# A change to a kernel

A Trainium2 kernel in Tile for eight cores. Each change is traced through the code before it is run; then its result is given, and at the end why.

## The inputs

From the reference program:

~~~python
kernel_name = 'mk_adj_resnorm_d4_adj_r2_f84c0d'
~~~

The reference program's inputs, by name, type and shape, before any split over the cores:

~~~text
x: bfloat16 [4096, 128]
adj: bfloat16 [4096, 4096]
L0_gnn_w_global: bfloat16 [1]
L0_gnn_w_local: bfloat16 [4096]
L0_gnn_W_agg: bfloat16 [128, 128]
L1_gnn_H_v: bfloat16 [128, 1]
L2_gnn_W1: bfloat16 [128, 16]
L2_gnn_W2: bfloat16 [16, 128, 128]
L2_gnn_b: bfloat16 [16, 128]
L3_gnn_W: bfloat16 [128, 128]
L3_gnn_b: bfloat16 [128]
~~~

## The kernel

This version passes the check below. Lines that stand in the diff are not repeated here, as marked.

~~~python
import concourse.bass as bass
from concourse import mybir
from concourse.masks import make_identity
AF = mybir.ActivationFunctionType
OP = mybir.AluOpType
AX = mybir.AxisListType
# ... lines 7 to 20 stand in the diff
def kernel(tc, ins, outs):
    nc = tc.nc
    pid = nc.sync.partition_id()
    with tc.sbuf_pool(name="const", bufs=1) as cp, tc.sbuf_pool(name="work", bufs=1) as wk, \
            tc.psum_pool(name="psum", bufs=1) as pp:
        with tc.manual_schedule():
            body(tc, nc, pid, ins, outs, cp, wk, pp)
def body(tc, nc, pid, ins, outs, cp, wk, pp):
    x, adj, out = ins["x"], ins["adj"], outs[0]
    act, dve, pool, pe, sp = nc.scalar, nc.vector, nc.gpsimd, nc.tensor, nc.sync
    A = cp.tile([128, 8, 4, 512], BF, name="A")
    AT = cp.tile([128, 32, 512], BF, name="AT")
    MK = cp.tile([128, 2, 32, 256], BF, name="MK")
# ... lines 34 to 50 stand in the diff
    b2 = cp.tile([16, 128], BF, name="b2")
    w3 = cp.tile([128, 128], BF, name="w3")
    hb = cp.tile([128, 128], BF, name="hb")
# ... lines 54 to 63 stand in the diff
        for h in range(2):
            eng = act if h and r == 0 else sp
            eng.dma_start(out=A[:, r, 2 * h:2 * h + 2, c0:c1], in_=ar[:, h, :, 512 * r + c0:512 * r + c1])
    def load_x(u0, u1):
# ... lines 68 to 93 stand in the diff
    sp.dma_start(out=b3[:], in_=ins["L3_gnn_b"][:].partition_broadcast(128))
    sp.dma_start(out=w2[:], in_=ins["L2_gnn_W2"].rearrange("k c f -> c k f"))
# ... lines 96 to 101 stand in the diff
    dve.memset(ZE[:, 0, 0:2], 0.0)
    dve.memset(ones[:], 1.0)
# ... lines 104 to 196 stand in the diff
            mv = wk.tile([128, n, 2], F32, name=name + "mv")
            rs = wk.tile([128, n], F32, name=name + "rs")
            nm = wk.tile([128, n], F32, name=name + "nm")
            for i, b in enumerate(bs):
                dve.bn_stats(st[:, i], y[:, b])
            for i in range(n):
                dve.bn_aggr(mv[:, i], st[:, i])
            return mv, rs, nm
        def ln_rstd(mv, rs):
            act.activation(rs[:], mv[:, :, 1], AF.Ln, bias=epst[:, 0:1])
            act.activation(rs[:], rs[:], AF.Exp, scale=-0.5)
        def ln_shift(mv, rs, nm):
            dve.scalar_tensor_tensor(nm[:], mv[:, :, 0], -1.0, rs[:], OP.mult, OP.mult)
        def ln_apply(dst, y, bs, rs, nm, engines):
            for i, b in enumerate(bs):
                e = engines[i]
                if e == "a":
                    act.activation(dst(b), y[:, b], AF.Identity, scale=rs[:, i:i + 1], bias=nm[:, i:i + 1])
# ... lines 215 to 243 stand in the diff
        x3f = x1f
        ob = wk.tile([128, 4, 128], BF, name="ob")
        y2 = wk.tile([128, 4, 128], F32, name="y2")
        y3 = y4 = y2
        rec = wk.tile([128, 4], F32, name="rec")
        nT = wk.tile([16, 512], BF, name="nT")
        x2T = wk.tile([128, 512], BF, name="x2T")
        yb = wk.tile([128, 512], BF, name="yb")
        base3 = wk.tile([128, 4, 128], F32, name="base3")
        rsum = wk.tile([128, 4], F32, name="rsum")
        okq = wk.tile([128, 2, 2], BF, name="okq")
# ... lines 255 to 293 stand in the diff
                pe.matmul(ck[:], lhsT=ones_b[:], rhs=okq[:, h, q:q + 1],
                          start=(h == 0 and q == 0), stop=(h == 1 and q == 1), skip_group_check=True)
        def residual1(h):
            for q in range(2):
# ... lines 298 to 314 stand in the diff
            nb = spreads[h, g] = bank(4 + g % 3, [128, 4, 256], BF, "nb")
            for i in range(4):
                for q in range(2):
# ... lines 318 to 395 stand in the diff
                mrow = fb.tile([128, 4], F32, name="mrow")
                dgt = fb.tile([128, 128], F32, name="dgt")
                rm = fb.tile([128, 4], F32, name="rm")
                ef = fb.tile([128, 4, 128], BF, name="ef")
                eT = fb.tile([128, 4, 128], BF, name="eT")
                xs32 = xs[:].rearrange("p u q f -> p (u q f)").bitcast(F32)
                acc = xs32[:, 0:516].rearrange("p (b f) -> p b f", b=4)
                zf = xs32[:, 516:1028].rearrange("p (b f) -> p b f", b=4)
                pen = xs32[:, 1028:1540].rearrange("p (b f) -> p b f", b=4)
                sP = bank(4, [128, 128], F32, "sP")
                tP = bank(5, [128, 4, 128], BF, "tP")
# ... lines 407 to 413 stand in the diff
                    for i in range(4):
                        dve.tensor_tensor(zf[:, i], a[:, i], sP[:], OP.mult)
                    dve.tensor_tensor(zf, zf, pen, OP.add)
                dve.memset(mrow[:], -1e38)
                dve.memset(acc, 0.0)
                with tc.For_i(0, 8, 1) as r:
                    for b in range(4):
                        true_logits(r, b)
                        dve.tensor_reduce(rm[:], zf, AX.X, OP.max)
                        dve.tensor_tensor(mrow[:], mrow[:], rm[:], OP.max)
                dve.tensor_scalar(mrow[:], mrow[:], -1.0, None, OP.mult)
                with tc.For_i(0, 8, 1) as r:
                    for b in range(4):
                        true_logits(r, b)
                        for i in range(4):
                            act.activation(ef[:, i], zf[:, i], AF.Exp, bias=mrow[:, i:i + 1])
                            pe.transpose(tP[:, i], ef[:, i], idb[:])
                        dve.tensor_copy(eT[:], tP[:])
                        xv = x1_all[:, b // 2, bass.ds(r, 1), b % 2, :].rearrange("p r f -> p (r f)")
                        for i in range(4):
                            pe.matmul(oP[i // 2][:, i % 2, 0:129], lhsT=eT[:, i], rhs=xv,
                                      start=(i % 2 == 0), stop=True, skip_group_check=True)
                        for h in range(2):
                            dve.tensor_tensor(acc[:, 2 * h:2 * h + 2], acc[:, 2 * h:2 * h + 2], oP[h][:, :, 0:129], OP.add)
                dve.tensor_scalar(mrow[:], acc[:, :, 128], 1e-30, None, OP.max)
# ... lines 439 to 449 stand in the diff
                for g in range(4):
                    spread(0, g)
                    scale_x(0, g)
# ... lines 453 to 459 stand in the diff
        acc2 = [bank(h, [128, 2, 256], F32, f"acc{h}") for h in range(2)]
        def node_bias(h):
            for q in range(2):
# ... lines 463 to 542 stand in the diff
            sp.dma_start(out=outr[h], in_=o_all[:, h])
~~~

## The check

Each version is built for the chip and then run in the instruction-level simulator with its race detector on. The run must end, and the outputs must be finite and agree with the reference within bounds. A version can fail by a data race, a semaphore race, a deadlock, NaN or inf, wrong values, a read of memory that it has not written, or a refusal by the build. The simulator fills memory that was never written with NaN and refuses most reads of bytes that still belong to an earlier tile. Tile gives a tile its slot at its first write; tiles of one tag take their slots in the order in which the code first writes them, while other ready work may be reordered; a deadlock over slots is found when the kernel is built.

## Change 1, to the kernel above

~~~diff
--- before.py
+++ after.py
@@ -7,14 +7,13 @@
 ET = mybir.EngineType
 BF = mybir.dt.bfloat16
 F32 = mybir.dt.float32
-U16 = mybir.dt.uint16
 I32 = mybir.dt.int32
 EPS = 1e-5
 RING = ("core_a", "core_b", "hbm")
 SUM_LO, SUM_HI = 0.007, 8000.0
 POOL_MUL = ((0, 1, 2), (0, 1, 2))
 DVE_MUL = ((), (3, 4))
-SPLIT_Z = (6, 7)
+SPLIT_Z = (0, 1, 2, 3, 4)
 GATHER = "R p q f -> S p R q f"
 def input_shard_spec():
     return {"adj": (RING, None), "L0_gnn_w_local": (RING,)}
@@ -34,17 +33,16 @@
     ZE = cp.tile([128, 2, 32, 256], BF, name="ZE")
     xs = cp.tile([128, 16, 2, 128], BF, name="xs")
     xo = cp.tile([128, 4, 128], BF, name="xo")
-    sc_all = cp.tile([128, 8, 4], F32, name="sc_all")
+    sc_all = cp.tile([128, 2, 8, 2], F32, name="sc_all")
     x1_all = cp.tile([128, 2, 8, 2, 129], BF, name="x1_all")
     z_all = cp.tile([128, 2, 8, 2, 129], BF, name="z_all")
     def as_rows(t):
         return t[:].rearrange("p h r q f -> p (h r q f)")[:, 0:4096].rearrange(
             "p (h r q f) -> p h r q f", h=2, r=8, q=2)
     x3_all, o_all = as_rows(x1_all), as_rows(z_all)
-    scr = ZE[:, 1].rearrange("p t i -> p (t i)")
-    scf32 = scr.bitcast(F32)
-    base = scf32[:, 0:512].rearrange("p (b f) -> p b f", b=4)
-    sB = scf32[:, 512:1024]
+    scf32 = ZE[:, 1].rearrange("p t i -> p (t i)").bitcast(F32)
+    base = scf32[:, 2048:2560].rearrange("p (b f) -> p b f", b=4)
+    sB = scf32[:, 2560:3072]
     wagg = cp.tile([128, 128], BF, name="wagg")
     w1 = cp.tile([128, 16], BF, name="w1")
     w2 = cp.tile([128, 16, 128], BF, name="w2")
@@ -54,10 +52,12 @@
     b3 = cp.tile([128, 128], BF, name="b3")
     wl = cp.tile([128, 4], BF, name="wl")
     wg = cp.tile([128, 1], BF, name="wg")
-    wlB = cp.tile([128, 512], BF, name="wlB")
     def bank(i, shape, dt, name):
         return pp.tile(shape, dt, name=name, tag=f"b{i}")
-    act.preload_act_table_set("natural_log_exp_and_others")
+    def blocks(h):
+        return (2 * h, 2 * h + 1)
+    def cols(h):
+        return slice(256 * h, 256 * h + 256)
     xr = x.rearrange("(u p q) f -> p u q f", u=16, q=2)
     ar = adj.rearrange("(h p q) j -> p h q j", h=2, q=2)
     def load_a(r, c0=0, c1=512):
@@ -68,26 +68,25 @@
         sp.dma_start(out=xs[:, u0:u1], in_=xr[:, u0:u1])
     load_a(0, 0, 256)
     load_a(0, 256, 512)
-    load_x(0, 2)
+    act.preload_act_table_set("natural_log_exp_and_others")
     load_a(1)
-    load_x(2, 4)
+    load_x(0, 4)
     sp.dma_start(out=wl[:].rearrange("p (h q) -> p h q", h=2),
                  in_=ins["L0_gnn_w_local"].rearrange("(h p q) -> p h q", h=2, q=2))
     sp.dma_start(out=wg[:], in_=ins["L0_gnn_w_global"][:].partition_broadcast(128))
-    sp.dma_start(out=wlB[:], in_=ins["L0_gnn_w_local"][:].partition_broadcast(128))
     load_a(2)
     load_x(4, 8)
     load_a(3)
     load_x(8, 12)
     load_a(4)
     load_x(12, 16)
+    load_a(5)
+    load_a(6)
+    load_a(7)
     sp.dma_start(out=xo[:].rearrange("p (h q) f -> p h q f", h=2),
                  in_=x[bass.ds(pid * 512, 512), :].rearrange("(h p q) f -> p h q f", h=2, q=2))
-    load_a(5)
     sp.dma_start(out=wagg[:], in_=ins["L0_gnn_W_agg"][:, :])
     sp.dma_start(out=hb[:], in_=ins["L1_gnn_H_v"][:, :].rearrange("f o -> (o f)").partition_broadcast(128))
-    load_a(6)
-    load_a(7)
     sp.dma_start(out=w3[:], in_=ins["L3_gnn_W"][:, :])
     sp.dma_start(out=w1[:], in_=ins["L2_gnn_W1"][:, :])
     sp.dma_start(out=b2[:], in_=ins["L2_gnn_b"][:, :])
@@ -96,6 +95,7 @@
     idb = cp.tile([128, 128], BF, name="idb")
     idf = cp.tile([128, 128], F32, name="idf")
     ones = cp.tile([128, 128], F32, name="ones")
+    ones_b = cp.tile([128, 1], BF, name="ones_b")
     epst = cp.tile([128, 1], F32, name="epst")
     x1b = wk.tile([128, 4, 129], BF, name="x1b")
     zb = wk.tile([128, 4, 129], BF, name="zb")
@@ -104,93 +104,19 @@
     dve.memset(epst[:], EPS)
     make_identity(nc, idb[:])
     make_identity(nc, idf[:])
+    pool.memset(ones_b[:], 1.0)
     pool.memset(x1b[:, :, 128:129], 1.0)
     pool.memset(zb[:, :, 128:129], 1.0)
     warm = bank(1, [128, 512], F32, "warm")
     for i in range(5):
         pe.matmul(warm[:], lhsT=ZE[:, 0, 0, 0:128], rhs=ZE[:, 0, 0:2, :].rearrange("p t i -> p (t i)"), start=True, stop=True)
-    with tc.collective(replica_groups=[list(range(8))], sems=9,
+    with tc.collective(replica_groups=[list(range(8))], sems=10,
                        shared_outs=[sc_all[:], x1_all[:], z_all[:]]) as cc:
         sems = iter(cc.sems)
         def send(dst, src, pat=GATHER):
             sem = next(sems)
             inc = cc.remote_dma_broadcast_einops(dst, src, remote_sem=sem, repeat=pat)
             return lambda: cc.wait_inc(sem, inc, acquire=[dst])
-        sg = wk.tile([128, 5], F32, name="sg")
-        s = wk.tile([128, 4], F32, name="s")
-        s2 = wk.tile([128, 4], F32, name="s2")
-        hc = wk.tile([128, 128], F32, name="hc")
-        hm = wk.tile([128, 1], F32, name="hm")
-        gb = wk.tile([128, 512], BF, name="gb")
-        w3T = wk.tile([128, 128], BF, name="w3T")
-        y = wk.tile([128, 4, 128], F32, name="y")
-        g = bank(0, [128, 512], F32, "g")
-        def transposes(u):
-            p = bank(4 + u % 4, [128, 2, 4, 128], BF, "tp")
-            for q in range(2):
-                for b in range(4):
-                    pe.transpose(p[:, q, b, :], A[:, u // 2, b, 256 * (u % 2) + q:256 * (u % 2) + 256:2], idb[:])
-            dst = AT[:, 2 * u:2 * u + 2, :].rearrange("p k (b i) -> p k b i", b=4)
-            if u < 15:
-                act.copy(dst, p[:])
-            else:
-                act.copy(dst[:, 0], p[:, 0])
-                dve.tensor_copy(dst[:, 1], p[:, 1])
-        def layer0(u):
-            for q in range(2):
-                pe.matmul(g[:], lhsT=xs[:, u, q, :], rhs=AT[:, 2 * u + q, :],
-                          start=(u == 0 and q == 0), stop=(u == 15 and q == 1))
-        def mask(r):
-            for h in range(2):
-                mk, at = MK[:, h, 4 * r:4 * r + 4], AT[:, 4 * r:4 * r + 4, 256 * h:256 * h + 256]
-                if r in POOL_MUL[h] + DVE_MUL[h]:
-                    dve.tensor_scalar(mk, at, 0.0, None, OP.not_equal)
-                else:
-                    dve.tensor_scalar(mk, at, 0.0, -1.0, OP.is_equal, OP.mult)
-        def sigmoids(step):
-            if step == 0:
-                dve.tensor_scalar(sg[:, 0:4], wl[:], -1.0, 87.0, OP.mult, OP.min)
-                dve.tensor_scalar(sg[:, 4:5], wg[:], -1.0, 87.0, OP.mult, OP.min)
-                dve.tensor_scalar(sB.rearrange("p (h q i) -> p h q i", h=2, q=2),
-                                  wlB[:].rearrange("p (h i q) -> p h q i", h=2, q=2), -1.0, 87.0, OP.mult, OP.min)
-            elif step == 1:
-                act.activation(sg[:], sg[:], AF.Exp)
-                act.activation(sB, sB, AF.Exp)
-            else:
-                dve.tensor_scalar(sg[:], sg[:], 1.0, None, OP.add)
-                dve.reciprocal(sg[:], sg[:])
-                dve.tensor_scalar(s[:], sg[:, 0:4], sg[:, 4:5], None, OP.mult)
-                dve.tensor_scalar(s2[:], s[:], -1.0, 2.0, OP.mult, OP.add)
-                dve.tensor_scalar(sB, sB, 1.0, None, OP.add)
-                dve.reciprocal(sB, sB)
-                dve.tensor_scalar(sB, sB, sg[:, 4:5], None, OP.mult)
-        for u in range(16):
-            r = u // 2
-            transposes(u)
-            if u >= 2:
-                layer0(u - 2)
-            if u % 2 == 0 and r >= 1:
-                mask(r - 1)
-            if u in (5, 7, 9):
-                sigmoids((u - 5) // 2)
-            if u == 13:
-                dve.tensor_reduce(hm[:], hb[:], AX.X, OP.add)
-                dve.tensor_scalar(hm[:], hm[:], 1.0 / 128, None, OP.mult)
-                dve.tensor_scalar(hc[:], hb[:], hm[:, 0:1], None, OP.subtract)
-                for b in range(4):
-                    pool.tensor_scalar(base[:, b], xo[:, b], s2[:, b:b + 1], 0.0, OP.mult, OP.add)
-        layer0(14)
-        layer0(15)
-        pa = [bank(1 + h, [128, 2, 128], F32, f"pa{h}") for h in range(2)]
-        for h in range(2):
-            cols = slice(256 * h, 256 * h + 256)
-            dve.tensor_tensor(gb[:, cols], g[:, cols], sB[:, cols], OP.mult)
-            for q in range(2):
-                b = 2 * h + q
-                pe.matmul(pa[h][:, q], lhsT=gb[:, b * 128:(b + 1) * 128], rhs=wagg[:],
-                          start=(q == 0), stop=True, skip_group_check=True)
-        for h in range(2):
-            dve.scalar_tensor_tensor(y[:, 2 * h:2 * h + 2], pa[h][:], 0.0, base[:, 2 * h:2 * h + 2], OP.max, OP.add)
         def ln_stats(y, bs, name):
             n = len(bs)
             st = wk.tile([128, n, 6], F32, name=name + "st")
@@ -215,29 +141,127 @@
                 else:
                     eng = dve if e == "v" else pool
                     eng.tensor_scalar(dst(b), y[:, b], rs[:, i:i + 1], nm[:, i:i + 1], OP.mult, OP.add)
+        sg = wk.tile([128, 5], F32, name="sg")
+        s = wk.tile([128, 4], F32, name="s")
+        s2 = wk.tile([128, 4], F32, name="s2")
+        hc = wk.tile([128, 128], F32, name="hc")
+        hm = wk.tile([128, 1], F32, name="hm")
+        gb = wk.tile([128, 512], BF, name="gb")
+        w3T = wk.tile([128, 128], BF, name="w3T")
+        y = wk.tile([128, 4, 128], F32, name="y")
+        g_ps = bank(0, [128, 512], F32, "g_ps")
+        def slots(u):
+            t = 16 * (u % 2) + 2 * (u // 2)
+            return slice(t, t + 2)
+        def transposes(u):
+            p = bank(4 + u % 4, [128, 2, 4, 128], BF, "tp")
+            for q in range(2):
+                for b in range(4):
+                    pe.transpose(p[:, q, b, :], A[:, u // 2, b, 256 * (u % 2) + q:256 * (u % 2) + 256:2], idb[:])
+            dst = AT[:, slots(u)].rearrange("p k (b i) -> p k b i", b=4)
+            if u < 15:
+                act.copy(dst, p[:])
+            else:
+                act.copy(dst[:, 0], p[:, 0])
+                dve.tensor_copy(dst[:, 1], p[:, 1])
+        def layer0(u):
+            for q in range(2):
+                pe.matmul(g_ps[:], lhsT=xs[:, u, q, :], rhs=AT[:, slots(u)][:, q, :],
+                          start=(u == 0 and q == 0), stop=(u == 15 and q == 1))
+        def mask(u):
+            grp = slots(u).start // 4
+            for h in range(2):
+                mk, at = MK[:, h, slots(u)], AT[:, slots(u), cols(h)]
+                if grp in POOL_MUL[h] + DVE_MUL[h]:
+                    dve.tensor_scalar(mk, at, 0.0, None, OP.not_equal)
+                else:
+                    dve.tensor_scalar(mk, at, 0.0, -1.0, OP.is_equal, OP.mult)
+        for u in range(16):
+            transposes(u)
+            if u >= 2:
+                layer0(u - 2)
+            if 2 <= u <= 14:
+                mask(u - 2)
+            if u == 5:
+                dve.tensor_scalar(sg[:, 0:4], wl[:], -1.0, 87.0, OP.mult, OP.min)
+                dve.tensor_scalar(sg[:, 4:5], wg[:], -1.0, 87.0, OP.mult, OP.min)
+            if u == 7:
+                act.activation(sg[:], sg[:], AF.Exp)
+            if u == 8:
+                dve.tensor_scalar(sg[:], sg[:], 1.0, None, OP.add)
+                dve.reciprocal(sg[:], sg[:])
+                dve.tensor_scalar(s[:], sg[:, 0:4], sg[:, 4:5], None, OP.mult)
+                dve.tensor_scalar(s2[:], s[:], -1.0, 2.0, OP.mult, OP.add)
+            if u == 10:
+                ps = bank(1, [128, 512], F32, "ps")
+                for b in range(4):
+                    pe.transpose(ps[:, 128 * b:128 * b + 128], s[:, b:b + 1].to_broadcast([128, 128]), idf[:])
+            if u == 11:
+                act.copy(sB, ps[:])
+        for b in range(4):
+            pool.tensor_scalar(base[:, b], xo[:, b], s2[:, b:b + 1], 0.0, OP.mult, OP.add)
+        dve.tensor_reduce(hm[:], hb[:], AX.X, OP.add)
+        dve.tensor_scalar(hm[:], hm[:], 1.0 / 128, None, OP.mult)
+        dve.tensor_scalar(hc[:], hb[:], hm[:, 0:1], None, OP.subtract)
+        layer0(14)
+        layer0(15)
         x1f = wk.tile([128, 4, 128], F32, name="x1f")
         sco = wk.tile([128, 4], F32, name="sco")
         junk = wk.tile([128, 4, 128], BF, name="junk")
         sraw = wk.tile([128, 4], F32, name="sraw")
-        ball = (0, 1, 2, 3)
-        mv0, rs0, nm0 = ln_stats(y, ball, "l0")
-        ln_rstd(mv0, rs0)
-        for b in range(4):
-            dve.tensor_tensor_reduce(junk[:, b], y[:, b], hc[:], 1.0, 0.0, OP.mult, OP.add, sraw[:, b:b + 1])
-        dve.tensor_tensor(sco[:], sraw[:], rs0[:], OP.mult)
-        w_sc = send(sc_all[:], sco[:], "R p b -> S p R b")
-        ln_shift(mv0, rs0, nm0)
-        ln_apply(lambda b: x1b[:, b, 0:128], y, ball, rs0, nm0, "vava")
-        w_x1 = [send(x1_all[:, h], x1b[:, 2 * h:2 * h + 2]) for h in range(2)]
-        mask(7)
-        for i, b in enumerate(ball):
-            pool.tensor_scalar(x1f[:, b], y[:, b], rs0[:, i:i + 1], nm0[:, i:i + 1], OP.mult, OP.add)
-        w_sc()
+        pa = [bank(1 + h, [128, 2, 128], F32, f"pa{h}") for h in range(2)]
+        scf = sc_all[:].rearrange("p h r q -> p (h r q)")
+        def gate(h):
+            dve.tensor_tensor(gb[:, cols(h)], g_ps[:, cols(h)], sB[:, cols(h)], OP.mult)
+            for q in range(2):
+                b = 2 * h + q
+                pe.matmul(pa[h][:, q], lhsT=gb[:, b * 128:(b + 1) * 128], rhs=wagg[:],
+                          start=(q == 0), stop=True, skip_group_check=True)
+        def stats0(h):
+            dve.scalar_tensor_tensor(y[:, 2 * h:2 * h + 2], pa[h][:], 0.0, base[:, 2 * h:2 * h + 2], OP.max, OP.add)
+            return ln_stats(y, blocks(h), f"l0{h}")
+        def scores(h, mv, rs):
+            ln_rstd(mv, rs)
+            for b in blocks(h):
+                dve.tensor_tensor_reduce(junk[:, b], y[:, b], hc[:], 1.0, 0.0, OP.mult, OP.add, sraw[:, b:b + 1])
+            dve.tensor_tensor(sco[:, 2 * h:2 * h + 2], sraw[:, 2 * h:2 * h + 2], rs[:], OP.mult)
+            return send(sc_all[:, h], sco[:, 2 * h:2 * h + 2], "R p q -> S p R q")
+        def rows1(h, mv, rs, nm):
+            ln_shift(mv, rs, nm)
+            ln_apply(lambda b: x1b[:, b, 0:128], y, blocks(h), rs, nm, "va")
+            return send(x1_all[:, h], x1b[:, 2 * h:2 * h + 2])
+        def logits(h, g):
+            for t in range(4 * g, 4 * g + 4):
+                at = AT[:, t].rearrange("p (h i) -> p h i", h=2)
+                if g in SPLIT_Z:
+                    dve.tensor_scalar(ZE[:, h, t], at[:, h], scf[:, t:t + 1], 60.0, OP.mult, OP.min)
+                elif h == 0:
+                    dve.tensor_scalar(ZE[:, :, t], at, scf[:, t:t + 1], 60.0, OP.mult, OP.min)
+        def exps(h, g):
+            ze = ZE[:, h, 4 * g:4 * g + 4]
+            act.activation(ze, ze, AF.Exp)
+        def mul_mask(eng, h, g):
+            ze = ZE[:, h, 4 * g:4 * g + 4]
+            eng.tensor_tensor(ze, ze, MK[:, h, 4 * g:4 * g + 4], OP.mult)
+        gate(0)
+        gate(1)
+        ln0 = stats0(0)
+        w_sc = [scores(0, *ln0[:2])]
+        w_x1 = [rows1(0, *ln0)]
+        ln1 = stats0(1)
+        w_sc[0]()
+        w_sc.append(scores(1, *ln1[:2]))
+        logits(0, 0)
+        exps(0, 0)
+        w_x1.append(rows1(1, *ln1))
+        w_sc[1]()
         for w in w_x1:
             w()
         tw = bank(3, [128, 128], BF, "tw")
         pe.transpose(tw[:], w3[:], idb[:])
         act.copy(w3T[:], tw[:])
+        for h, ln in enumerate((ln0, ln1)):
+            ln_apply(lambda b: x1f[:, b], y, blocks(h), ln[1], ln[2], "pp")
         x2b = wk.tile([128, 4, 128], BF, name="x2b")
         x2f = wk.tile([128, 4, 128], F32, name="x2f")
         x3b = wk.tile([128, 4, 128], BF, name="x3b")
@@ -255,39 +279,23 @@
         oki = wk.tile([1, 1], I32, name="oki")
         u_sb = wk.tile([128, 4, 4, 256], BF, name="u_sb")
         node = wk.tile([128, 2, 16], BF, name="node")
-        scf = sc_all[:].rearrange("p r b -> p (r b)")
+        x1v = x1_all[:].rearrange("p h r q f -> p (h r q) f")
+        zv = z_all[:].rearrange("p h r q f -> p (h r q) f")
+        x3v = x3_all.rearrange("p h r q f -> p (h r q) f")
         num = [bank(h, [128, 2, 256], F32, f"num{h}") for h in range(2)]
-        def logits(h, r):
-            for t in range(4 * r, 4 * r + 4):
-                at = AT[:, t].rearrange("p (h i) -> p h i", h=2)
-                if r in SPLIT_Z:
-                    dve.tensor_scalar(ZE[:, h, t], at[:, h], scf[:, t:t + 1], 60.0, OP.mult, OP.min)
-                elif h == 0:
-                    dve.tensor_scalar(ZE[:, :, t], at, scf[:, t:t + 1], 60.0, OP.mult, OP.min)
-        def exps(h, r):
-            ze = ZE[:, h, 4 * r:4 * r + 4]
-            act.activation(ze, ze, AF.Exp)
-        def mul_mask(eng, h, r):
-            ze = ZE[:, h, 4 * r:4 * r + 4]
-            eng.tensor_tensor(ze, ze, MK[:, h, 4 * r:4 * r + 4], OP.mult)
         started = set()
-        def attend(src, h, rs_, stop=False):
-            for r in rs_:
-                for b in range(4):
+        def attend(src, h, gs, stop=False):
+            for g in gs:
+                for t in range(4 * g, 4 * g + 4):
                     for q in range(2):
-                        pe.matmul(num[h][:, q, 0:129], lhsT=src[:, h, 4 * r + b, 128 * q:128 * q + 128],
-                                  rhs=x1_all[:, b // 2, r, b % 2, :],
-                                  start=(h not in started), stop=(stop and r == rs_[-1] and b == 3), skip_group_check=True)
+                        pe.matmul(num[h][:, q, 0:129], lhsT=src[:, h, t, 128 * q:128 * q + 128], rhs=x1v[:, t, :],
+                                  start=(h not in started), stop=(stop and g == gs[-1] and t % 4 == 3), skip_group_check=True)
                         started.add(h)
-        def half(h):
-            return (2 * h, 2 * h + 1), slice(256 * h, 256 * h + 256)
-        ones_b = wk.tile([128, 1], BF, name="ones_b")
-        pool.memset(ones_b[:], 1.0)
         def row_sums(h):
             rc, sm = rec[:, 2 * h:2 * h + 2], num[h][:, :, 128]
             dve.tensor_scalar(rc, sm, 1e-30, None, OP.max)
+            dve.tensor_scalar(okq[:, h], sm, SUM_LO, None, OP.is_ge)
             dve.reciprocal(rc, rc)
-            dve.tensor_scalar(okq[:, h], sm, SUM_LO, None, OP.is_ge)
             dve.scalar_tensor_tensor(okq[:, h], sm, SUM_HI, okq[:, h], OP.is_le, OP.mult)
         def count_ok(h):
             for q in range(2):
@@ -298,17 +306,15 @@
                 b = 2 * h + q
                 dve.scalar_tensor_tensor(y2[:, b], num[h][:, q, 0:128], rec[:, b:b + 1], x1f[:, b], OP.mult, OP.add)
         def x2_t(h):
-            _, cols = half(h)
             tp = bank(3, [128, 256], BF, "tp2")
             for q in range(2):
                 pe.transpose(tp[:, q * 128:(q + 1) * 128], x2b[:, 2 * h + q], idb[:])
-            dve.tensor_copy(x2T[:, cols], tp[:])
+            dve.tensor_copy(x2T[:, cols(h)], tp[:])
         def nodes(h):
-            _, cols = half(h)
             nd = bank(3, [128, 2, 16], F32, "nd")
             for q in range(2):
-                pe.matmul(nd[:, q], lhsT=x2T[:, 256 * h + 128 * q:256 * h + 128 * q + 128], rhs=w1[:],
-                          start=(q == 0), stop=True, skip_group_check=True)
+                c = 256 * h + 128 * q
+                pe.matmul(nd[:, q], lhsT=x2T[:, c:c + 128], rhs=w1[:], start=(q == 0), stop=True, skip_group_check=True)
             dve.tensor_copy(node[:], nd[:])
         spreads = {}
         def spread(h, g):
@@ -318,78 +324,80 @@
                     pe.transpose(nb[:, i, q * 128:(q + 1) * 128],
                                  node[:, q, 4 * g + i:4 * g + i + 1].to_broadcast([128, 128]), idb[:])
         def scale_x(h, g):
-            _, cols = half(h)
-            dve.tensor_tensor(u_sb[:, g], spreads[h, g][:], x2T[:, cols].unsqueeze(1).to_broadcast([128, 4, 256]), OP.mult)
+            dve.tensor_tensor(u_sb[:, g], spreads[h, g][:], x2T[:, cols(h)].unsqueeze(1).to_broadcast([128, 4, 256]), OP.mult)
         def contract(h, g, zp):
             for i in range(4):
                 for q in range(2):
                     pe.matmul(zp[:, q], lhsT=u_sb[:, g, i, q * 128:(q + 1) * 128], rhs=w2[:, 4 * g + i],
                               start=(g == 0 and i == 0 and q == 0), stop=(g == 3 and i == 3), skip_group_check=True)
         def node_n(h):
-            _, cols = half(h)
             np_ = bank(3, [16, 256], F32, "np")
-            pe.matmul(np_[:], lhsT=w1[:], rhs=x2T[:, cols], start=True, stop=True)
-            act.copy(nT[:, cols], np_[:])
-        for r in range(8):
-            if r >= 3:
-                attend(MK, 0, [r])
-        for r in range(8):
-            logits(0, r)
-            exps(0, r)
-        for r in POOL_MUL[0]:
-            mul_mask(pool, 0, r)
-        attend(ZE, 0, [3, 0, 4, 5, 1, 6, 2, 7], stop=True)
+            pe.matmul(np_[:], lhsT=w1[:], rhs=x2T[:, cols(h)], start=True, stop=True)
+            act.copy(nT[:, cols(h)], np_[:])
+        attend(MK, 0, [4, 5, 6])
+        for g in range(1, 8):
+            logits(0, g)
+            exps(0, g)
+            if g in (1, 2, 3):
+                mask(12 + g)
+        for g in POOL_MUL[0]:
+            mul_mask(pool, 0, g)
+        attend(MK, 0, [3])
+        attend(ZE, 0, [0, 3])
+        attend(MK, 0, [7])
+        attend(ZE, 0, [4, 1, 5, 6, 2, 7], stop=True)
+        for g in range(3):
+            logits(1, g)
         ck = bank(2, [1, 1], F32, "ck")
         row_sums(0)
+        residual1(0)
+        ln0 = ln_stats(y2, blocks(0), "l10")
+        attend(MK, 1, [5, 6, 7])
         count_ok(0)
-        residual1(0)
-        mv, rs, nm = ln_stats(y2, (0, 1), "l10")
-        attend(MK, 1, [5, 6, 7])
-        for r in (0, 1, 2):
-            logits(1, r)
-            exps(1, r)
-        ln_rstd(mv, rs)
-        ln_shift(mv, rs, nm)
-        ln_apply(lambda b: x2b[:, b], y2, (0, 1), rs, nm, "vv")
-        for r in (3, 4, 5, 6, 7):
-            logits(1, r)
-            exps(1, r)
-        for r in POOL_MUL[1]:
-            mul_mask(pool, 1, r)
-        ln_apply(lambda b: x2f[:, b], y2, (0, 1), rs, nm, "pp")
+        logits(1, 3)
+        for g in (0, 1, 5):
+            exps(1, g)
+        ln_rstd(*ln0[:2])
+        ln_shift(*ln0)
+        ln_apply(lambda b: x2b[:, b], y2, blocks(0), *ln0[1:], "vv")
+        logits(1, 4)
+        for g in (3, 4, 2, 6, 7):
+            exps(1, g)
+        for g in POOL_MUL[1]:
+            mul_mask(pool, 1, g)
+        ln_apply(lambda b: x2f[:, b], y2, blocks(0), *ln0[1:], "pp")
+        attend(ZE, 1, [5])
         x2_t(0)
         attend(ZE, 1, [0])
         nodes(0)
         mul_mask(dve, 1, 3)
+        spread(0, 0)
         attend(ZE, 1, [3])
-        spread(0, 0)
         spread(0, 1)
         mul_mask(dve, 1, 4)
-        attend(ZE, 1, [1, 4])
         scale_x(0, 0)
+        attend(ZE, 1, [4, 1])
         spread(0, 2)
+        scale_x(0, 1)
+        scale_x(0, 2)
+        attend(ZE, 1, [6, 2, 7], stop=True)
         spread(0, 3)
-        scale_x(0, 1)
-        attend(ZE, 1, [5])
         zp0 = bank(7, [128, 2, 128], F32, "zp0")
-        contract(0, 0, zp0)
-        attend(ZE, 1, [6, 2, 7], stop=True)
+        for g in range(3):
+            contract(0, g, zp0)
         row_sums(1)
+        residual1(1)
+        ln1 = ln_stats(y2, blocks(1), "l11")
         count_ok(1)
-        residual1(1)
-        mv1, rs1, nm1 = ln_stats(y2, (2, 3), "l11")
+        scale_x(0, 3)
         dve.tensor_scalar(oki[:], ck[:], 511.5, None, OP.is_ge)
-        ln_rstd(mv1, rs1)
-        contract(0, 1, zp0)
-        scale_x(0, 2)
-        ln_shift(mv1, rs1, nm1)
-        ln_apply(lambda b: x2b[:, b], y2, (2, 3), rs1, nm1, "va")
-        scale_x(0, 3)
-        contract(0, 2, zp0)
         contract(0, 3, zp0)
+        ln_rstd(*ln1[:2])
+        ln_shift(*ln1)
+        ln_apply(lambda b: x2b[:, b], y2, blocks(1), *ln1[1:], "va")
         node_n(0)
         dve.tensor_copy(zb[:, 0:2, 0:128], zp0[:])
-        ln_apply(lambda b: x2f[:, b], y2, (2, 3), rs1, nm1, "pp")
+        ln_apply(lambda b: x2f[:, b], y2, blocks(1), *ln1[1:], "pp")
         ok = nc.values_load(oki[0:1, 0:1], engines=[ET.PE, ET.Activation, ET.DVE, ET.Pool, ET.SP], min_val=0, max_val=1)
         with tc.If(ok < 1):
             with tc.sbuf_pool(name="fb", bufs=1) as fb:
@@ -407,7 +415,7 @@
                 oP = [bank(6 + h, [128, 2, 256], F32, f"oP{h}") for h in range(2)]
                 A6 = A[:].rearrange("p r b (h c q) -> p r b h c q", h=2, q=2)
                 def true_logits(r, b):
-                    dve.tensor_scalar(dgt[:], idf[:], sc_all[:, bass.ds(r, 1), b], None, OP.mult)
+                    dve.tensor_scalar(dgt[:], idf[:], sc_all[:, b // 2, bass.ds(r, 1), b % 2], None, OP.mult)
                     pe.matmul(sP[:], lhsT=ones[:], rhs=dgt[:], start=True, stop=True)
                     a = A6[:, bass.ds(r, 1), :, b // 2, :, b % 2].rearrange("p r b c -> p (r b) c")
                     dve.tensor_scalar(pen, a, 0.0, -3e38, OP.is_equal, OP.mult)
@@ -439,11 +447,11 @@
                 dve.reciprocal(mrow[:], mrow[:])
                 for i in range(4):
                     dve.scalar_tensor_tensor(y2[:, i], acc[:, i, 0:128], mrow[:, i:i + 1], x1f[:, i], OP.mult, OP.add)
-                mvf, rsf, nmf = ln_stats(y2, ball, "fb")
-                ln_rstd(mvf, rsf)
-                ln_shift(mvf, rsf, nmf)
-                ln_apply(lambda b: x2b[:, b], y2, ball, rsf, nmf, "vvvv")
-                ln_apply(lambda b: x2f[:, b], y2, ball, rsf, nmf, "vvvv")
+                lnf = ln_stats(y2, (0, 1, 2, 3), "fb")
+                ln_rstd(*lnf[:2])
+                ln_shift(*lnf)
+                ln_apply(lambda b: x2b[:, b], y2, (0, 1, 2, 3), *lnf[1:], "vvvv")
+                ln_apply(lambda b: x2f[:, b], y2, (0, 1, 2, 3), *lnf[1:], "vvvv")
                 x2_t(0)
                 nodes(0)
                 zpf = bank(7, [128, 2, 128], F32, "zpf")
@@ -453,7 +461,7 @@
                     contract(0, g, zpf)
                 node_n(0)
                 dve.tensor_copy(zb[:, 0:2, 0:128], zpf[:])
-        wz0 = send(z_all[:, 0], zb[:, 0:2])
+        w_z = [send(z_all[:, 0], zb[:, 0:2])]
         x2_t(1)
         nodes(1)
         zp1 = bank(2, [128, 2, 128], F32, "zp1")
@@ -463,80 +471,71 @@
                 b = 2 * h + q
                 pe.matmul(acc2[h][:, q, 0:128], lhsT=nT[:, b * 128:(b + 1) * 128], rhs=b2[:],
                           start=(q == 0), stop=False, skip_group_check=True)
-        def spmm2(jh, ih, rs_):
-            for r in rs_:
-                for qj in range(2):
-                    t = 4 * r + 2 * jh + qj
-                    for q in range(2):
-                        b = 2 * ih + q
-                        pe.matmul(acc2[ih][:, q, 0:129], lhsT=AT[:, t, b * 128:(b + 1) * 128],
-                                  rhs=z_all[:, jh, r, qj, :], start=False,
-                                  stop=(jh == 1 and r == 7 and qj == 1), skip_group_check=True)
-        wz0()
+        def spmm2(ih, ts):
+            for t in ts:
+                for q in range(2):
+                    b = 2 * ih + q
+                    pe.matmul(acc2[ih][:, q, 0:129], lhsT=AT[:, t, b * 128:(b + 1) * 128], rhs=zv[:, t, :],
+                              start=False, stop=(t == 31), skip_group_check=True)
+        w_z[0]()
         for g in range(4):
             spread(1, g)
             if g >= 2:
                 scale_x(1, g - 2)
         scale_x(1, 2)
         scale_x(1, 3)
+        node_bias(0)
         contract(1, 0, zp1)
         contract(1, 1, zp1)
         node_n(1)
         contract(1, 2, zp1)
         contract(1, 3, zp1)
         dve.tensor_copy(zb[:, 2:4, 0:128], zp1[:])
-        wz1 = send(z_all[:, 1], zb[:, 2:4])
-        wz1()
-        node_bias(0)
+        w_z.append(send(z_all[:, 1], zb[:, 2:4]))
+        w_z[1]()
         node_bias(1)
-        spmm2(0, 0, range(8))
-        spmm2(0, 1, range(8))
-        spmm2(1, 0, range(8))
-        spmm2(1, 1, range(8))
+        spmm2(0, range(16))
+        spmm2(1, range(16))
+        spmm2(0, range(16, 32))
+        spmm2(1, range(16, 32))
         w_x3 = []
         for h in range(2):
-            bs = (2 * h, 2 * h + 1)
             dve.scalar_tensor_tensor(y3[:, 2 * h:2 * h + 2], acc2[h][:, :, 0:128], 0.0,
                                      x2f[:, 2 * h:2 * h + 2], OP.max, OP.add)
-            mv, rs, nm = ln_stats(y3, bs, f"l2{h}")
-            ln_rstd(mv, rs)
-            ln_shift(mv, rs, nm)
-            ln_apply(lambda b: x3b[:, b], y3, bs, rs, nm, "va")
+            ln = ln_stats(y3, blocks(h), f"l2{h}")
+            ln_rstd(*ln[:2])
+            ln_shift(*ln)
+            ln_apply(lambda b: x3b[:, b], y3, blocks(h), *ln[1:], "va")
             w_x3.append(send(x3_all[:, h], x3b[:, 2 * h:2 * h + 2]))
             dve.tensor_copy(rsum[:, 2 * h:2 * h + 2], acc2[h][:, :, 128])
-            ln_apply(lambda b: x3f[:, b], y3, bs, rs, nm, "pp")
+            ln_apply(lambda b: x3f[:, b], y3, blocks(h), *ln[1:], "pp")
         for w in w_x3:
             w()
-        for b in ball:
+        for b in range(4):
             dve.scalar_tensor_tensor(base3[:, b], b3[:], rsum[:, b:b + 1], x3f[:, b], OP.mult, OP.add)
         g3 = [bank(4 + h, [128, 256], F32, f"g3{h}") for h in range(2)]
-        def spmm3(jh, ih):
-            for r in range(8):
-                for qj in range(2):
-                    t = 4 * r + 2 * jh + qj
-                    pe.matmul(g3[ih][:], lhsT=x3_all[:, jh, r, qj, :], rhs=AT[:, t, 256 * ih:256 * ih + 256],
-                              start=(jh == 0 and r == 0 and qj == 0), stop=(jh == 1 and r == 7 and qj == 1))
-        spmm3(0, 0)
-        spmm3(0, 1)
-        spmm3(1, 0)
+        def spmm3(ih, ts):
+            for t in ts:
+                pe.matmul(g3[ih][:], lhsT=x3v[:, t, :], rhs=AT[:, t, cols(ih)], start=(t == 0), stop=(t == 31))
+        spmm3(0, range(16))
+        spmm3(1, range(16))
+        spmm3(0, range(16, 32))
         outr = out.rearrange("(r h p q) f -> h p r q f", r=8, h=2, q=2)
         w_o = []
         for h in range(2):
-            bs = (2 * h, 2 * h + 1)
-            cols = slice(256 * h, 256 * h + 256)
-            dve.tensor_copy(yb[:, cols], g3[h][:])
+            dve.tensor_copy(yb[:, cols(h)], g3[h][:])
             if h == 0:
-                spmm3(1, 1)
+                spmm3(1, range(16, 32))
             p4 = bank(6 + h, [128, 2, 128], F32, f"p4{h}")
             for q in range(2):
                 b = 2 * h + q
                 pe.matmul(p4[:, q], lhsT=yb[:, b * 128:(b + 1) * 128], rhs=w3T[:],
                           start=(q == 0), stop=True, skip_group_check=True)
             dve.tensor_tensor(y4[:, 2 * h:2 * h + 2], p4[:], base3[:, 2 * h:2 * h + 2], OP.add)
-            mv, rs, nm = ln_stats(y4, bs, f"l3{h}")
-            ln_rstd(mv, rs)
-            ln_shift(mv, rs, nm)
-            ln_apply(lambda b: ob[:, b], y4, bs, rs, nm, "va")
+            ln = ln_stats(y4, blocks(h), f"l3{h}")
+            ln_rstd(*ln[:2])
+            ln_shift(*ln)
+            ln_apply(lambda b: ob[:, b], y4, blocks(h), *ln[1:], "va")
             w_o.append(send(o_all[:, h], ob[:, 2 * h:2 * h + 2]))
         for h in range(2):
             w_o[h]()
~~~

### Trace

1. The diff, in order.
 - Constants: `U16` goes; `SPLIT_Z` becomes (0,1,2,3,4).
 - `sc_all` becomes [128,2,8,2]; `base` and `sB` move inside `ZE[:, 1]`; `wlB` goes; `blocks` and `cols` are added.
 - DMA order: `xo` and several loads move; the table preload moves after `load_a(0)`.
 - `ones_b` moves to the const pool.
 - Collective: `sems=10`; scores and rows are sent per half.
 - Layer 0: `slots(u)` reorders AT and MK tiles; `ps` (tag b1) builds `sB`.
 - Attention, spmm2 and spmm3 iterate over t through `x1v`, `zv`, `x3v`.
 - The order of `scale_x`, `contract`, `node_bias` changes; the fallback reads the new `sc_all`.

2. Removed names. `U16`, `wlB`, `scr`, `ball`, `half` and the old `g` have no remaining reader in the resulting text. Every old `cols = slice(...)` assignment inside `body` is deleted too, so nothing makes the function `cols` a slice. The four helpers that unpacked `half(h)` now call `cols(h)`. No name fault.

3. Tile numbering. `t = 16 * (u % 2) + 2 * (u // 2)`: u=0 gives 0,1; u=1 gives 16,17; u=7 gives 22,23; u=14 gives 14,15; u=15 gives 30,31. So t = 16h + 2r + q with r = u//2 and h = u%2, covering 0..31 once. `scf` flattens (h r q), as do `x1v`, `zv` and `x3v`, all with that same t. `layer0` pairs `xs[:, u, q]` (row 256u+2p+q) with `AT[:, slots(u)][:, q, :]`, whose transpose source is column 256(u%2)+2p+q of rank u//2. The numberings agree.

4. Are all mask tiles written before use? The loop runs `mask(u - 2)` for u=2..14, so 0..12; then `mask(12 + g)` for g=1,2,3 gives 13,14,15. Groups 4,5,6 come from u=1,3,5,7,9,11, written before `attend(MK, 0, [4, 5, 6])`. Group 3 needs u=12,14 and group 7 needs u=13,15; both attends follow the g loop. For h=1, [5,6,7] come later. A group lies wholly in one parity, with `grp = slots(u).start // 4`, so u=12 and u=14 both yield 3. Multiplying forms are 0,1,2 for h=0 and 0..4 for h=1; additive attends are 3..7 and 5..7. Each group is handled exactly once.

5. ZE coverage. h=0: [0,3] plus [4,1,5,6,2,7], eight groups. h=1: 5, 0, 3, 4, 1, 6, 2, 7, eight. Logits for h=1: groups 0..4 are split, called as range(3), 3 and 4; groups 5,6,7 are written for both halves by `logits(0, g)`. The exps for h=1 are 0,1,5,3,4,2,6,7, each after its logits. Pool multiplies 0,1,2 and DVE multiplies 3,4 before their attends. Nothing is read early.

6. Does moved scratch collide with logits? f32 2048:2560 is bf16 4096:5120, t=16..19; `sB` is t=20..23. `logits(0, 5)` does overwrite `sB`, but `gate(0)` and `gate(1)` come first in the code and read the same tile bytes. `logits(0, 4)` is split and leaves `ZE[:, 1, 16:20]` alone; `logits(1, 4)` comes much later than `stats0(1)`. The early `logits(0, 0)` writes only `ZE[:, 0, 0:4]`. The order is tracked through the one tile ZE.

7. The new `sB`. `s` is completed at u=8; at u=10 four f32 transposes of `s[:, b:b+1].to_broadcast([128, 128])` fill `ps`, 512 f32 = 2048 bytes, exactly one bank. Input, identity and output are all f32, which suits a transpose that writes its input dtype. Result: ps[j,128b+i] = s[i,b], matching AT's column 128b+i and `wl`'s (h q) columns. `s` is already local times global, as the old `sB` was. Can a transpose's clear harm the open `g_ps` sum? The Trainium skill's PSUM page limits the clear to the written bank and its quadrants; `g_ps` is b0, `ps` is b1. `act.copy` may read PSUM and write f32 SBUF.

8. Bank slots by first write. b0: g_ps, num0, acc0. b1: warm, ps, pa0, num1, acc1. b2: pa1, ck, zp1. `attend(MK, 0, ...)` comes after both gates, so g_ps is free. Early `node_bias(0)` needs num0 finished (`residual1(0)`) and `nT` columns 0:256 (`node_n(0)`), both earlier. acc0 column 128 has its bit cleared by the q=0 start, so the first spmm2 write overwrites. `spread(0, 3)` reuses b4 after `scale_x(0, 0)`, an earlier DVE line. `row_sums(1)` waits only for the attend that precedes `spread(0, 3)`. No cycle.

9. Semaphores. Sends: sc 2, x1 2, z 2, x3 2, o 2 = 10, equal to `sems=10`; each takes its own. Every core issues sc half 0 and x1 half 0 before `w_sc[0]()`, so no core waits for something that a peer issues behind that wait. `logits(0, 0)` reads scf columns 0..3, half 0, already acquired; groups 4..7 follow `w_sc[1]()`. Half 0 is bytes 0..63 and half 1 is 64..127, so a late remote write misses the early read.

10. Aliased remote buffers. Can a peer's x3 land in x1_all while attention still reads it? x3 half 0 needs acc2[0], hence every core's z half 1, sent only after that core's num[1] was consumed. Can o land in z_all during spmm2? The first o needs g3[0], hence all x3 half 1, each sent after that core's acc2[1] ended. Both chains hold.

11. Send sources. `x1b[:, 2:4]` and `sco[:, 2:4]` are written while halves 0 may be in flight; the byte ranges are disjoint. The ones column of `x1b` is set by Pool long before. `ones_b` is also filled before any use.

12. Matmul flags. `attend` stops at the last group with t%4==3; spmm2 stops at t=31; spmm3 starts at t=0 and stops at 31 for each of g3[0], g3[1], with `spmm3(1, range(16, 32))` before its `yb` copy. Ranges 0..15 use half 0 and 16..31 half 1, after the matching wait.

13. Fallback: `sc_all[:, b // 2, bass.ds(r, 1), b % 2]` is [128,1] and picks the same node as `x1_all[:, b // 2, r, b % 2]`. `lnf` unpacks as mv, rs, nm, and the new names l00, l01 clash with none.

14. Weighing. No fault follows from the printed lines. The riskiest new access is `logits(0, 0)` ahead of the second score exchange; `w_sc[0]()` and the byte split of `sc_all` close it. Next is `sB` through `ps`, closed by the bank and layout match. The forecast is that the check passes.

Verdict before the run: it passes the check (chance of passing: 84 in 100).

### Result

The version passed the check.

## Why change 1 passed

A near version read memory that it had not written, or went out of bounds:

~~~text
concourse.bass_interp.WorkerFailure: Worker process crashed during simulation: 1 (exit code 1), 2 (exit code 1), 3 (exit code 1), 4 (exit code 1), 5 (exit code 1), 6 (exit code 1), 7 (exit code 1), 8 (exit code 1)
Worker 1 raised RuntimeError: Attempt to read data for sbuf tensor MK_109 (id: 8) accessed memory that's uninitialized
(The other workers' errors are in this exception's `raised`, and on stderr.)
~~~

From that version to this one:

~~~diff
--- before.py
+++ after.py
@@ -335,19 +335,16 @@
             pe.matmul(np_[:], lhsT=w1[:], rhs=x2T[:, cols(h)], start=True, stop=True)
             act.copy(nT[:, cols(h)], np_[:])
-        attend(MK, 0, [3])
+        attend(MK, 0, [4, 5, 6])
         for g in range(1, 8):
             logits(0, g)
             exps(0, g)
-            if g == 1:
-                mask(13)
-            if g == 2:
-                mask(14)
-            if g == 3:
-                mask(15)
+            if g in (1, 2, 3):
+                mask(12 + g)
         for g in POOL_MUL[0]:
             mul_mask(pool, 0, g)
-        attend(ZE, 0, [3])
-        attend(MK, 0, [4, 5, 6, 7])
-        attend(ZE, 0, [0, 4, 1, 5, 6, 2, 7], stop=True)
+        attend(MK, 0, [3])
+        attend(ZE, 0, [0, 3])
+        attend(MK, 0, [7])
+        attend(ZE, 0, [4, 1, 5, 6, 2, 7], stop=True)
         for g in range(3):
             logits(1, g)
~~~

The fragile place is the first masked attend. The rank loop runs `mask(u - 2)` only for `2 <= u <= 14`, so u=0 to 12 are masked there. The masks for 13, 14 and 15 come inside `for g in range(1, 8)`. By `t = 16 * (u % 2) + 2 * (u // 2)`, group 3 (t=12..15) needs u=12 and u=14; group 7 (t=28..31) needs u=13 and u=15. Groups 4, 5 and 6 need only u=1 to 11.

The passing version puts `attend(MK, 0, [4, 5, 6])` before the loop and `attend(MK, 0, [3])` and `attend(MK, 0, [7])` after it, so each read follows its mask.

The near version had `attend(MK, 0, [3])` first. MK at t=14 and t=15 was then read before `mask(14)`, and the simulator reported an uninitialized read of `MK_109`. The message names the tile, not the columns; t=14 is the first unwritten one in the order in which `attend` reads. Its `[4, 5, 6, 7]` stood after the loop and was safe.

The deciding rule, from the check and the message, is that a read may not precede the write of its bytes. A later write in the code gives an earlier read nothing to wait for.

On a chip. No chip run of this version is shown, and a pass in the simulator leaves that open.

The trace in hindsight. The forecast was right. Step 4 decided it: it lists which masks fall inside the rank loop and which follow, and assigns groups 3 and 7 their writers u=12,14 and u=13,15, of which only u=12 is masked in the rank loop. Those counts recompute, and the near version's message confirms that this order matters. Step 2 is false in one detail: of the four helpers that unpacked `half(h)`, only `x2_t`, `scale_x` and `node_n` call `cols(h)`, while `nodes` now computes `c = 256 * h + 128 * q`; its conclusion, no name fault, stands. Step 9 reasons as if `w_sc[0]()` could hold a core; the call itself executes nothing, and later accesses of the buffer in `acquire=` wait, so its conclusion stands. The pass settles, for the simulator, the open doubts on `sB` inside `ZE[:, 1]`, the early `logits(0, 0)` and the aliased `x3_all` and `o_all`. No step rested on left-out lines or a guess.

To carry over. When a change renumbers tiles so that one group is filled by several loop trips, and defers some of those fills, list the writing trip of every column of each group and check that the first read of the group stands after the last of them.
